# A change to a kernel

A Trainium2 kernel in raw Bass. Each change is traced through the code before it is run; then its result is given, and at the end why.

## The inputs

The reference program's inputs, by name, type and shape:

~~~text
x: float32 [8, 512, 256]
ctx_1024: float32 [8, 1024, 256]
g_xattn: float32 [1]
g_ffn: float32 [1]
L0_xattn_Wq: float32 [256, 512]
L0_xattn_Wk: float32 [256, 512]
L0_xattn_Wv: float32 [256, 512]
L0_xattn_Wo: float32 [512, 256]
L0_xattn_bo: float32 [256]
L0_ffn_router_weight: float32 [8, 256]
L0_ffn_ff_pre_act_weight: float32 [8, 1024, 256]
L0_ffn_gate_weight: float32 [8, 1024, 256]
L0_ffn_ff_post_act_weight: float32 [8, 256, 1024]
~~~

## The kernel

This version passes the check below. Parts that the changes do not touch are left out, as marked.

~~~python
from contextlib import ExitStack
import concourse.bass as bass
from concourse import mybir
from concourse.bass import ds
F32 = mybir.dt.float32
F32R = mybir.dt.float32r
BF16 = mybir.dt.bfloat16
I32 = mybir.dt.int32
U32 = mybir.dt.uint32
ALU = mybir.AluOpType
ACT = mybir.ActivationFunctionType
AX = mybir.AxisListType
P = 128
B, N, D = 8, 512, 256
M = 1024
H, DH = 8, 64
INNER = H * DH
T = B * N
KC = D // P
QT = N // P
KT = M // P
UNITS = H * QT
PAIRS = H // 2
SCALE = DH ** -0.5
LN_EPS = 1e-5
E = 8
GROUPS = P // E
GT = T // GROUPS
FF = 1024
FC = FF // P
EPS = 1.1920929e-07
CAPACITY = (T * 2 * 5 + 4 * E - 1) // (4 * E)
WEIGHT_BITS = 30
CHUNK = 256
ST = CHUNK // P
LEAST_CHUNKS = 3
MOST_CHUNKS = 2 * T // CHUNK + LEAST_CHUNKS * E
PAD = LEAST_CHUNKS * CHUNK
PIECE = 512
PIECES = 3 * KC * FF // PIECE
PER_WEIGHT = PIECES // 3
BEHIND = 3
ROWS = T + PAD
RW = D + 4
JOBS = {
# ... lines 46 to 70 left out
LN_STEPS = 6
GATE_STEPS = 27
RANK_STEPS = 5
CONSTS = 16
NEXT_FROM = 22
SLOT_OF = {job: u for u, jobs in JOBS.items() for job in jobs}
END_STEPS = 29
class Body:
    def __init__(self, b, prev, own, nxt, offset, before):
        self.b, self.prev, self.own, self.nxt, self.before = b, prev, own, nxt, before
# ... lines 81 to 99 left out
    def results(self, u):
        if u > 0:
            return self.steps[u - 1]
        return [(job, c - RING) for job, c in self.before.steps[-1]] if self.before else []
    def of(self, b):
        return Body(b, self.prev, self.own, self.nxt, self.offset, self.before)
    def place(self, job):
        if SLOT_OF[job] < NEXT_FROM:
            return self.where[job]
        return self.before.where[job] - RING
RING = Body(1, True, True, True, 0, None).end
START = Body(-1, False, False, True, RING, None)
FIRST = Body(0, False, True, True, START.end - RING, START)
MIDDLE = Body(1, True, True, True, FIRST.end - RING, None)
MIDDLE.before = MIDDLE
LAST = Body(B - 1, True, True, False, MIDDLE.end - RING, MIDDLE)
END = Body(B, True, False, False, LAST.end - RING, LAST)
assert RING % 2 == 0 and MIDDLE.end - RING == FIRST.end - RING
def at(b, per_batch, n):
    return b * per_batch + n
def until(eng, sem, value):
    if not isinstance(value, int) or value > 0:
        eng.wait_ge(sem, value)
def build(nc, x, ctx_t, g_attn, g_ffn, wq, wk, wv, wo, bo, rw_t, w1_t, wg_t, w2_t, out):
    lists = nc.dram_tensor("lists", (E * ROWS, RW), F32, kind="Internal").ap()
    weights_of = nc.dram_tensor("weights_of", (E * ROWS, 1), F32, kind="Internal").ap()
    with ExitStack() as ctx:
        def sem(name):
            return ctx.enter_context(nc.semaphore(name))
        def tile(where, name, shape, dt=F32):
            return where.enter_context(nc.sbuf_tensor(name, shape, dt))
        ident = tile(ctx, "ident", [P, P])
        tanh_g = tile(ctx, "tanh_g", [P, 2])
        assigned = tile(ctx, "assigned", [P, E, T // P])
        list_end = tile(ctx, "list_end", [P, E])
        expert_row = tile(ctx, "expert_row", [P, E])
        same_expert = tile(ctx, "same_expert", [P, P])
        before_it = tile(ctx, "before_it", [P, P])
# ... lines 138 to 156 left out
        x_sum = tile(attn, "x_sum", [P, QT, D])
        rows = tile(attn, "rows", [P, QT, RW])
        bias_o = tile(attn, "bias_o", [P, D])
        rw = tile(attn, "rw", [P, KC, E])
# ... lines 161 to 188 left out
        attn.close()
        moe = ExitStack()
        w_raw = [tile(moe, f"{n}_raw", [P, KC * FF]) for n in ("w1", "wg", "w2")]
        w_parts = [[[tile(moe, f"{n}_{part}{i}", [P, KC * FF], F32R) for n in ("w1", "wg", "w2")]
                    for part in "hl"] for i in range(2)]
        w_h, w_l = [parts[0] for parts in w_parts], [parts[1] for parts in w_parts]
        e_rows = tile(moe, "e_rows", [P, ST, RW])
        et_h = tile(moe, "et_h", [P, KC, CHUNK], F32R)
        et_l = tile(moe, "et_l", [P, KC, CHUNK], F32R)
        silu = tile(moe, "silu", [P, CHUNK])
        act_f = tile(moe, "act_f", [P, 2, CHUNK])
        act_h = tile(moe, "act_h", [P, FC, CHUNK], F32R)
        act_l = tile(moe, "act_l", [P, FC, CHUNK], F32R)
        y = tile(moe, "y", [P, ST, D])
        pad_rows = tile(moe, "pad_rows", [P, ST, RW])
        zeros = tile(moe, "zeros", [P, PAD // P, D])
        y_weight = tile(moe, "y_weight", [P, ST])
        next_token = tile(moe, "next_token", [P, ST])
        y_token = tile(moe, "y_token", [P, ST], U32)
        y_at = tile(moe, "y_at", [P, ST], U32)
        e_base = tile(moe, "e_base", [P, 1])
        by_expert = tile(moe, "by_expert", [P, GT])
        work = tile(moe, "work", [P, 5, GT])
        threshold = tile(moe, "threshold", [P, 1], I32)
        candidate = tile(moe, "candidate", [P, 1], I32)
        raised = tile(moe, "raised", [P, 1], I32)
        bit = tile(moe, "bit", [P, 1], I32)
        bit_f = tile(moe, "bit_f", [P, 1])
        counts = tile(moe, "counts", [P, 4])
        table_f = tile(moe, "table_f", [P, 3, E])
        table = tile(moe, "table", [P, 4, E], I32)
        moe.close()
        banks = ExitStack()
        scores = banks.enter_context(nc.psum_tensor("scores", [P, 2, M], F32))
        turned = banks.enter_context(nc.psum_tensor("turned", [P, KT, P], F32))
        ring = banks.enter_context(nc.psum_tensor("ring", [P, 2, 512], F32))
        banks.close()
        banks = ExitStack()
        ffn1 = banks.enter_context(nc.psum_tensor("ffn1", [P, 4, 2, CHUNK], F32))
        e_turned = banks.enter_context(nc.psum_tensor("e_turned", [P, KC, CHUNK], F32))
        ffn2 = banks.enter_context(nc.psum_tensor("ffn2", [P, ST, 512], F32))
        misc = banks.enter_context(nc.psum_tensor("misc", [P, 512], F32))
# ... lines 231 to 270 left out
        gathered = sem("gathered")
        search_seq = sem("search_seq")
        search_bits = sem("search_bits")
        counted = sem("counted")
        summed = sem("summed")
        masked = sem("masked")
        ranked = sem("ranked")
        kept = sem("kept")
        wsum_done = sem("wsum_done")
        table_done = sem("table_done")
        fw_done = sem("fw_done")
        fw_stored = sem("fw_stored")
        pads_ready = sem("pads_ready")
        pads_stored = sem("pads_stored")
        first_pads = sem("first_pads")
        w_loaded = [sem(f"w_loaded{i}") for i in range(3)]
        w_first_hi = sem("w_first_hi")
        w_hi = sem("w_hi")
        w_split = sem("w_split")
        rows_loaded = sem("rows_loaded")
        e_turned_done = sem("e_turned_done")
        et_hi = sem("et_hi")
        et_lo = sem("et_lo")
        ffn1_done = sem("ffn1_done")
        silu_done = sem("silu_done")
        act_done = sem("act_done")
# ... lines 297 to 305 left out
        added = sem("added")
        def alone(eng):
            eng.sem_inc(waited, 1)
        def wait_filled(eng, body, c):
            eng.wait_ge(filled, at(body.b, RING, c + 1))
        def wait_drained(eng, body, c):
            until(eng, drained[c % 2], at(body.b, RING // 2, c // 2 + 1))
        def wait_all_drained(eng, body, places):
            for bank in range(2):
                of_bank = [c for c in places if c % 2 == bank]
                if of_bank:
                    wait_drained(eng, body, max(of_bank))
        def batches(eng, run):
            run(START)
            run(FIRST)
            for b in range(1, B - 1):
                run(MIDDLE.of(b))
            run(LAST)
            run(END)
        def wait_hi(eng, kind, b, n):
            eng.wait_ge(hi_done[kind], at(b, hi_events[kind], n + 1))
        def of_batch(body, job, u):
            kind, i, j = job
            b = body.b
            if kind == "o":
                return (b - 1 if u < 5 else b), i
            if u >= NEXT_FROM:
                b = b + 1
            return b, {"q": i, "k": 2 * i + j, "v": 4 * i + j, "x": i}[kind]
        def load_w(eng, i, e):
            w = (w1_t, wg_t, w2_t)[i]
            k = w.shape[0] // E
            eng.dma_start(w_raw[i][:, :].rearrange("p (c n) -> p c n", c=k // P),
                          w[ds(e * k, k), :].rearrange("(c p) n -> p c n", p=P))\
                .then_inc(w_loaded[i], 16)
        def pad_lists(eng, half):
            eng.wait_ge(table_done, 1)
            with eng.Fori(half * E // 2, (half + 1) * E // 2) as e:
                n = eng.value_load(table[0:1, 2, ds(e, 1)], min_val=0, max_val=T)
                row = eng.snap(n + e * ROWS)
                eng.dma_start(lists[ds(row, CHUNK), :].rearrange("(q p) c -> p q c", p=P),
                              pad_rows[:, :, :]).then_inc(pads_stored, 16)
        block = ctx.enter_context(nc.Block())
        @block.sync
        def _(sp):
            def load_x(b, dst, s):
                sp.dma_start(dst[:, :, :], x[ds(b * N, N), :].rearrange("(q p) d -> p q d", p=P))\
                    .then_inc(s, 16)
            def load_ctx(b, half):
                src = ctx_t[ds(b * D, D), half * (M // 2):(half + 1) * (M // 2)]
                sp.dma_start(ctx_raw[:, :, :], src.rearrange("(c p) m -> p c m", p=P))\
                    .then_inc(ctx_loaded, 16)
            def store_sum(b):
                sp.dma_start(out[ds(b * N, N), :].rearrange("(q p) d -> p q d", p=P), x_sum[:, :, :])\
                    .then_inc(sum_stored, 16)
            def start():
                load_x(0, x_in, x_loaded)
                load_ctx(0, 0)
                for i, (w, dst) in enumerate(((wq, probs[:, 0, :]), (wk, probs[:, 1, :]),
                                              (wv, x_sum[:, :, :].rearrange("p q d -> p (q d)")))):
                    sp.dma_start(dst.rearrange("p (c n) -> p c n", c=KC),
                                 w.rearrange("(c p) n -> p c n", p=P)).then_inc(raw_loaded[i], 16)
                sp.dma_start(tanh_g[:, 0:1], g_attn.partition_broadcast(P)).then_inc(small_loaded, 16)
                sp.dma_start(tanh_g[:, 1:2], g_ffn.partition_broadcast(P)).then_inc(small_loaded, 16)
                sp.dma_start(bias_o[:, :], bo.partition_broadcast(P)).then_inc(small_loaded, 16)
                sp.dma_start(rw[:, :, :], rw_t.rearrange("(c p) e -> p c e", p=P))\
                    .then_inc(small_loaded, 16)
                sp.wait_ge(ctx_split, 1)
                load_ctx(0, 1)
                sp.wait_ge(consts, CONSTS)
                for e in range(E):
                    sp.dma_start(lists[e * ROWS + CHUNK:e * ROWS + PAD, :]
                                 .rearrange("(q p) c -> p q c", p=P), rows[:, 0:(LEAST_CHUNKS - 1) * ST, :])\
                        .then_inc(first_pads, 16)
            def load_wo():
                for half in range(2):
                    sp.wait_ge(weights_split, 3 + half)
                    for copy_ in range(2):
                        sp.dma_start(x_sum[copy_ * DH:(copy_ + 1) * DH, :, :],
                                     wo[half * (INNER // 2):(half + 1) * (INNER // 2), :]
                                     .rearrange("(h p) d -> p h d", p=DH))\
                            .then_inc(raw_loaded[3 + half], 16)
                sp.wait_ge(weights_split, 5)
            def run(body):
                b = body.b
                if body is START:
                    start()
                    return
                if body.nxt:
                    wait_filled(sp, body, body.place(("v", 0, 0)))
                    alone(sp)
                    load_x(b + 1, x_in, x_loaded)
                if body.prev:
                    wait_drained(sp, body, body.where[("w", 1, 3)])
                    alone(sp)
                    store_sum(b - 1)
                if body.prev:
                    sp.wait_ge(sum_stored, at(b, 16, 0))
                    alone(sp)
                    sp.wait_ge(normed[1], at(b, QT, 0))
                    alone(sp)
                else:
                    load_wo()
                if body.own:
                    load_x(b, x_sum, sum_loaded)
                if body.nxt:
                    sp.wait_ge(ctx_split, at(b, 2, 2))
                    alone(sp)
                    if body.prev:
                        wait_filled(sp, body, body.where[("l", 0, 0)])
                        alone(sp)
                    load_ctx(b + 1, 0)
                    sp.wait_ge(ctx_split, at(b, 2, 3))
                    alone(sp)
                    load_ctx(b + 1, 1)
                elif body.own:
                    wait_filled(sp, body, max(body.where[job] for job in
                                              (("q", 3, 0), ("k", 3, 1), ("v", 1, 3))))
                    alone(sp)
                    for i in range(3):
                        load_w(sp, i, 0)
            batches(sp, run)
            sp.wait_ge(pads_ready, 3)
            sp.wait_ge(w_split, PIECES)
            for i in range(3):
                load_w(sp, i, 1)
            pad_lists(sp, 0)
            sp.wait_ge(pads_stored, 16 * E)
            def load_rows(row):
                sp.dma_start(e_rows[:, :, :],
                             lists[ds(row, CHUNK), :].rearrange("(q p) c -> p q c", p=P))\
                    .then_inc(rows_loaded, 16)
            sp.wait_ge(listed, 16 * 2 * QT * B)
            def expert(e, reload):
                chunks = sp.value_load(table[0:1, 0, ds(e, 1)], min_val=LEAST_CHUNKS, max_val=T // CHUNK)
                before = sp.value_load(table[0:1, 1, ds(e, 1)], min_val=0, max_val=MOST_CHUNKS)
                with sp.Fori(0, chunks) as j:
                    free = sp.snap(before + j + 1)
                    row = sp.snap(e * ROWS + j * CHUNK)
                    sp.wait_ge(e_turned_done, free)
                    sp.wait_ge(token_seen, free)
                    alone(sp)
                    load_rows(row)
                if reload:
                    for i in range(3):
                        sp.wait_ge(w_split, at(e, PIECES, PIECES + PER_WEIGHT * (i + 1)))
                        alone(sp)
                        load_w(sp, i, e + 2)
            with sp.Fori(0, E - 2) as e:
                expert(e, True)
            with sp.Fori(E - 2, E) as e:
                expert(e, False)
            total = sp.value_load(table[0:1, 3, 0:1], min_val=LEAST_CHUNKS, max_val=MOST_CHUNKS)
            free = sp.snap(total + 1)
            all_added = sp.snap(total * (16 * ST) + 16 * ST)
            sp.wait_ge(e_turned_done, free)
            sp.wait_ge(token_seen, free)
            alone(sp)
            load_rows(0)
            sp.wait_ge(rows_loaded, 16)
            sp.wait_ge(added, all_added)
            alone(sp)
        @block.gpsimd
        def _(pool):
            def const(ins):
                ins.then_inc(consts, 1)
# ... lines 472 to 476 left out
            const(nc.gpsimd.memset(same_group[:, :], 0.0))
            const(nc.gpsimd.memset(rows[:, :, :], 0.0))
            const(nc.gpsimd.iota(rev[:, :], [[-1, E]], base=E, channel_multiplier=0,
                                 allow_small_or_imprecise_dtypes=True))
            const(nc.gpsimd.iota(token[:, :], [[P, QT]], base=0, channel_multiplier=1,
                                 allow_small_or_imprecise_dtypes=True))
            const(nc.gpsimd.iota(expert_row[:, :], [[ROWS, E]], base=0, channel_multiplier=0,
                                 allow_small_or_imprecise_dtypes=True))
            const(nc.gpsimd.iota(list_end[:, :], [[ROWS, E]], base=0, channel_multiplier=0,
                                 allow_small_or_imprecise_dtypes=True))
            pool.wait_ge(consts, 7)
            const(nc.gpsimd.iota(rows[:, :, D:D + 1], [[P, QT], [0, 1]], base=T + CHUNK,
                                 channel_multiplier=1, allow_small_or_imprecise_dtypes=True))
            const(nc.gpsimd.affine_select(out=ident[:, :], in_=ident[:, :], compare_op=ALU.is_equal,
                                          fill=0.0, base=0, pattern=[[-1, P]], channel_multiplier=1))
            const(nc.gpsimd.affine_select(out=earlier[:, :], in_=earlier[:, :],
                                          compare_op=ALU.is_gt, fill=0.0, base=0, pattern=[[1, P]],
                                          channel_multiplier=-1))
            grid = same_expert[:, :].rearrange("p (e c) -> p e c", e=E)
            const(nc.gpsimd.affine_select(out=grid, in_=grid, compare_op=ALU.is_ge, fill=0.0, base=0,
                                          pattern=[[-GROUPS, E], [0, GROUPS]], channel_multiplier=1))
            pool.wait_ge(consts, 15)
            const(nc.gpsimd.affine_select(out=grid, in_=grid, compare_op=ALU.is_ge, fill=0.0,
                                          base=GROUPS - 1, pattern=[[GROUPS, E], [0, GROUPS]],
                                          channel_multiplier=-1))
            def more_consts():
                nc.gpsimd.affine_select(out=before_it[:, :], in_=same_expert[:, :],
                                        compare_op=ALU.is_gt, fill=0.0, base=0, pattern=[[1, P]],
                                        channel_multiplier=-1).then_inc(more_done, 1)
                group = same_group[:, :].rearrange("p (e c) -> p e c", e=E)
                for k in range(E):
                    pool.wait_ge(more_done, 1 + k)
                    nc.gpsimd.affine_select(out=group, in_=group, compare_op=ALU.not_equal, fill=1.0,
                                            base=-GROUPS * k, pattern=[[0, E], [-1, GROUPS]],
                                            channel_multiplier=1).then_inc(more_done, 1)
            def split_ctx(b, half):
                part = slice(half * (M // 2), (half + 1) * (M // 2))
                pool.wait_ge(ctx_loaded, at(b, 32, 16 * (half + 1)))
                alone(pool)
                nc.gpsimd.tensor_scalar(ctx_h[:, :, part], ctx_raw[:, :, :], 1.0, 1.0,
                                        ALU.mult, ALU.mult).then_inc(ctx_hi, 1)
                pool.wait_ge(ctx_hi, at(b, 2, half + 1))
                nc.gpsimd.tensor_tensor(ctx_l[:, :, part], ctx_raw[:, :, :],
                                        ctx_h[:, :, part].bitcast(F32), ALU.subtract)\
                    .then_inc(ctx_split, 1)
            def make_pads():
                nc.gpsimd.memset(zeros[:, :, :], 0.0).then_inc(pads_ready, 1)
                nc.gpsimd.memset(pad_rows[:, :, :], 0.0).then_inc(pads_ready, 1)
                pool.wait_ge(pads_ready, 2)
                nc.gpsimd.iota(pad_rows[:, :, D:D + 1], [[P, ST], [0, 1]], base=T,
                               channel_multiplier=1, allow_small_or_imprecise_dtypes=True)\
                    .then_inc(pads_ready, 1)
            def power(which, b):
                pool.wait_ge(var_done[which], at(b, 1, 1))
                nc.gpsimd.tensor_tensor(norm[:, which, 1, :], norm[:, which, 0, :], minus_half[:, :],
                                        ALU.pow).then_inc(pow_done[which], 1)
            def normalise(which, b, src, dst):
                pool.wait_ge(ln_ready[which], at(b, 1, 1))
                alone(pool)
                for q in range(QT):
                    nc.gpsimd.tensor_scalar(dst[:, q, 0:D], src[:, q, :],
                                            norm[:, which, 4, q:q + 1], norm[:, which, 5, q:q + 1],
                                            ALU.mult, ALU.add).then_inc(normed[which], 1)
            def scatter(b, i):
                q, k = i // 2, i % 2
                if i == 0:
                    pool.wait_ge(list_row_done, at(b, 1, 1))
                    alone(pool)
                nc.gpsimd.indirect_dma_start(
                    lists[:, :], bass.IndirectOffsetOnAxis(ap=list_row[:, k, q:q + 1], axis=0),
                    rows[:, q, :], None).then_inc(listed, 16)
            def run(body):
                b = body.b
                for u in range(len(body.steps)):
                    if u % 2 == 0 and (body.own if u > 0 else body.prev):
                        pool.wait_ge(rec_done, at(b, UNITS // 2, u // 2))
                        alone(pool)
                        for n in (u - 2, u - 1):
                            k = n % 4
                            nc.gpsimd.tensor_scalar(probs[:, k, :], probs[:, k, :],
                                                    row_rec[:, k:k + 1], 1.0,
                                                    ALU.mult, ALU.mult).then_inc(scaled, 1)
                    if body is FIRST and u == 3:
                        more_consts()
                    if body is END and u == 13:
                        make_pads()
                    if body.prev:
                        if u == 8:
                            power(1, b - 1)
                        if u == 11:
                            pool.wait_ge(first_pads, 16 * E)
                            normalise(1, b - 1, x_sum, rows)
                        if body.own and u in (29, 30):
                            for k in range(QT):
                                scatter(b - 1, QT * (u - 29) + k)
                        if u == UNITS - 1:
                            pool.wait_ge(listed, at(b - 1, 16 * 2 * QT, 16 * 2 * QT))
                            alone(pool)
                    if body.own and u == 14:
                        pool.wait_ge(sum_loaded, at(b, 16, 16))
                        pool.wait_ge(bias_done, 1)
                        nc.gpsimd.tensor_tensor(
                            x_sum[:, :, :], x_sum[:, :, :],
                            bias_o[:, :].unsqueeze(1).to_broadcast([P, QT, D]), ALU.add)\
                            .then_inc(biased, 1)
                    if body.nxt:
# ... lines 583 to 587 left out
                            if body.own:
                                wait_filled(pool, body, max(body.where[job] for job in
                                                            (("k", 3, 1), ("v", 1, 3))))
                            split_ctx(b + 1, 0)
                        if u == 24:
                            split_ctx(b + 1, 1)
                if body is END:
                    for i in range(2 * QT):
                        scatter(b - 1, i)
            batches(pool, run)
            pool.wait_ge(listed, 16 * 2 * QT * B)
            pool.wait_ge(sum_stored, 16 * B)
            pool.wait_ge(pads_ready, 3)
            nc.gpsimd.dma_start(out[T:ROWS, :].rearrange("(q p) d -> p q d", p=P), zeros[:, :, :])\
                .then_inc(added, 16)
            nc.gpsimd.dma_start(weights_of.rearrange("(e t) o -> e (t o)", e=E)[:, T:ROWS],
                                zeros[0:E, 0:PAD // D, :].rearrange("p q d -> p (q d)"))\
                .then_inc(added, 16)
            pool.wait_ge(added, 16 * ST)
            pool.wait_ge(fw_stored, 16 * E)
            pool.wait_ge(pads_stored, 16 * E)
            def gather(g):
                pool.wait_ge(token_done, g + 1)
                alone(pool)
                for st in range(ST):
                    nc.gpsimd.indirect_dma_start(
                        y_weight[:, st:st + 1], None, weights_of[:, :],
                        bass.IndirectOffsetOnAxis(ap=y_at[:, st:st + 1], axis=0))\
                        .then_inc(weight_here, 16)
            def scatter_add(g):
                pool.wait_ge(added, g * (16 * ST) + 16 * ST)
                for st in range(ST):
                    pool.wait_ge(y_done[st], g + 2)
                    alone(pool)
                    nc.gpsimd.indirect_dma_start(
                        out[:, :], bass.IndirectOffsetOnAxis(ap=y_token[:, st:st + 1], axis=0),
                        y[:, st, :], None, compute_op=ALU.add).then_inc(added, 16)
            pool.wait_ge(table_done, 1)
            with pool.Fori(0, E) as e:
                chunks = pool.value_load(table[0:1, 0, ds(e, 1)], min_val=LEAST_CHUNKS,
                                         max_val=T // CHUNK)
                before = pool.value_load(table[0:1, 1, ds(e, 1)], min_val=0,
                                         max_val=MOST_CHUNKS)
                with pool.Fori(0, chunks) as j:
                    g = pool.snap(before + j)
                    gather(g)
                    scatter_add(g)
        def passes(out_, st, mv, start, stop):
            (sh, sl), (mh, ml) = st, mv
            nc.tensor.matmul(out_, sh, mh, start=start, stop=False)
            nc.tensor.matmul(out_, sh, ml, start=False, stop=False)
            return nc.tensor.matmul(out_, sl, mh, start=False, stop=stop)
        @block.tensor
        def _(pe):
# ... lines 642 to 644 left out
            def make_scores(body, u):
                b, pair, q = body.b, u // (2 * QT), u // 2 % QT
                buf, toks = pair % 2, slice(q * P, (q + 1) * P)
                if q == 0:
                    wait_all_drained(pe, body, [body.place(("q", pair, 0))] +
                                     [body.place(("k", pair, keys)) for keys in range(2)])
                until(pe, exp_done, at(b, UNITS, u))
                for n, (st, mv) in enumerate(((q_h, k_h), (q_h, k_l), (q_l, k_h))):
                    for half in range(2):
                        cols = slice(half * 512, (half + 1) * 512)
                        for ab in range(2):
                            head = slice(ab * DH, (ab + 1) * DH)
                            last = nc.tensor.matmul(scores[:, ab, cols], st[head, buf, toks],
                                                    mv[head, buf, cols], start=n == 0, stop=n == 2)
                            if n == 2 and half == 1:
                                last.then_inc(scores_done, 1)
            def turn(body, n):
                pe.wait_ge(scaled, at(body.b, UNITS, n + 1))
                for j in range(2):
                    until(pe, pt_lo, at(body.b, 2 * UNITS, 2 * n - 1 + j))
                    for kt in range(4 * j, 4 * j + 4):
                        last = nc.tensor.transpose(turned[:, kt, :],
                                                   probs[:, n % 4, kt * P:(kt + 1) * P], ident[:, :])
                    last.then_inc(turned_done, 1)
            def wait_for_job(body, u, what):
# ... lines 670 to 677 left out
                if kind == "w":
                    if body is FIRST and j == 0:
                        pe.wait_ge(weights_split, 5)
                    o = ("o", H * i + H // 2 + 1 + j // 2 * 2, 0)
# ... lines 682 to 684 left out
                if what in (("v", 0, 0), ("k", 0, 1)):
                    pe.wait_ge(ctx_split, at(b + 1, 2, 1 + j))
                    if body is START and kind == "v":
                        pe.wait_ge(weights_split, 3)
                if kind == "q" and i == 0:
                    reads = [body.where[("x", 0, 0)], body.where[("x", 1, 0)]]
                    if body is START:
                        pe.wait_ge(weights_split, 1)
                if kind == "h":
# ... lines 694 to 761 left out
            def run(body):
                for u, jobs in enumerate(body.steps):
                    if body.own and u % 2 == 0:
                        make_scores(body, u)
                    if body.prev if u < 2 else body.own:
                        turn(body, u - 2)
                    for what, c in jobs:
                        reads = wait_for_job(body, u, what)
                        wait_all_drained(pe, body, reads + [c - 2])
                        do_job(what, ring[:, c % 2, :])
# ... lines 772 to 779 left out
            pe.wait_ge(more_done, E + 1)
            pe.wait_ge(table_done, 1)
            turns = pe.value_load(table[0:1, 3, 1:2], min_val=1, max_val=WEIGHT_BITS)
            with pe.Fori(0, turns) as i:
                pe.wait_ge(counted, i + 1)
                nc.tensor.matmul(misc[:, 0:1], same_expert[:, :], counts[:, 0:1],
                                 start=True, stop=True).then_inc(summed, 1)
            pe.wait_ge(masked, 1)
            nc.tensor.matmul(misc[:, 0:1], same_expert[:, :], counts[:, 1:2], start=True, stop=True)
# ... lines 789 to 791 left out
            nc.tensor.matmul(misc[:, GT:2 * GT], same_group[:, :], work[:, 3, :],
                             start=True, stop=True).then_inc(wsum_done, 1)
            def turn_rows(loaded):
                pe.wait_ge(rows_loaded, loaded)
                for kc in range(KC):
                    for st in range(ST):
                        last = nc.tensor.transpose(e_turned[:, kc, st * P:(st + 1) * P],
                                                   e_rows[:, st, kc * P:(kc + 1) * P], ident[:, :])
                last.then_inc(e_turned_done, 1)
            def up(g, c, parity):
                pe.wait_ge(act_done, g * FC + c + 1)
                for i in range(2):
                    for kc in range(KC):
                        cols = slice(kc * FF + c * P, kc * FF + (c + 1) * P)
                        last = passes(ffn1[:, c % 4, i, :],
                                      (w_h[parity][i][:, cols], w_l[parity][i][:, cols]),
                                      (et_h[:, kc, :], et_l[:, kc, :]), kc == 0, kc == KC - 1)
                last.then_inc(ffn1_done, 1)
            def down(g, c, parity):
                pe.wait_ge(act_lo, g * FC + c + 1)
                for st in range(ST):
                    if c == 0:
                        pe.wait_ge(y_done[st], g + 1)
                    toks, cols = slice(st * P, (st + 1) * P), slice(c * D, (c + 1) * D)
                    last = passes(ffn2[:, st, 0:D], (act_h[:, c, toks], act_l[:, c, toks]),
                                  (w_h[parity][2][:, cols], w_l[parity][2][:, cols]),
                                  c == 0, c == FC - 1)
                    if c == FC - 1:
                        last.then_inc(ffn2_done, 1)
            def chunk(g, parity, follows):
                pe.wait_ge(et_lo, g + 1)
                for c in range(FC):
                    up(g, c, parity)
                    if c == 0 and follows:
                        down(g - 1, FC - 1, parity)
                    if c == FC - 2:
                        turn_rows(g * 16 + 32)
                    if c >= BEHIND:
                        down(g, c - BEHIND, parity)
                for c in range(FC - BEHIND, FC - 1):
                    down(g, c, parity)
            turn_rows(16)
            with pe.Fori(0, E // 2) as pair:
                for parity in range(2):
# ... lines 836 to 840 left out
                    with pe.Fori(1, chunks) as j:
                        chunk(pe.snap(before + j), parity, True)
                    down(pe.snap(before + chunks - 1), FC - 1, parity)
        @block.scalar
        def _(act):
            act.sem_inc(y_done[0], 1)
            def hi(dst, src):
                return nc.scalar.activation(dst, src, ACT.Copy)
            def split_raw(i, raw, dst, loads):
                act.wait_ge(raw_loaded[i], 16 * loads)
                hi(dst, raw).then_inc(raw_hi, 1)
# ... lines 852 to 876 left out
            def high_turned(b, n):
                toks = slice((n // 2 % 2) * P, (n // 2 % 2 + 1) * P)
                for j in range(2):
                    act.wait_ge(turned_done, at(b, 2 * UNITS, 2 * n + j + 1))
                    keys = slice(4 * j, 4 * j + 4)
                    hi(pt_h[:, n % 2, keys, toks], turned[:, keys, :]).then_inc(pt_hi, 1)
            def exponent(b, n):
                k = n % 4
                act.wait_ge(neg_done, at(b, UNITS, n + 1))
                nc.scalar.activation(probs[:, k, :], scores[:, n % 2, :], ACT.Exp,
                                     bias=neg_max[:, k:k + 1], accum_out=row_sum[:, k:k + 1])\
                    .then_inc(exp_done, 1)
            def run(body):
                b = body.b
                for u in range(len(body.steps)):
# ... lines 892 to 903 left out
                    if body.prev and u == 21:
                        wait_drained(act, body, body.where[("l", 0, 0)])
                        nc.scalar.activation(gate[:, 1, :, :], gate[:, 0, :, :], ACT.Exp)\
                            .then_inc(gate_exp, 1)
                    if body is END and u == 8:
                        wait_filled(act, body, body.where[("w", 1, 3)])
                        for i in range(3):
                            act.wait_ge(w_loaded[i], 16)
                            hi(w_h[0][i][:, :], w_raw[i][:, :]).then_inc(w_first_hi, 1)
                    if body is START and u in (19, 23):
                        flat = x_sum[:, :, :].rearrange("p q d -> p (q d)")
                        parts = (wq_h, probs[:, 0, :]), (wk_h, probs[:, 1, :]), (wv_h, flat)
                        for i in ((0,) if u == 19 else (1, 2)):
                            dst, raw = parts[i]
                            split_raw(i, raw, dst[:, :, :].rearrange("p c n -> p (c n)"), 1)
                    if body is FIRST and u in (5, 9):
                        half = (u - 5) // 4
                        part = slice(half * 4, half * 4 + 4)
                        act.wait_ge(raw_loaded[3 + half], 16 * 2)
                        hi(wo_x[DH:P, part, :], x_sum[DH:P, :, :])
                        hi(wo_h[:, part, :], x_sum[:, :, :]).then_inc(raw_hi, 1)
            act.wait_ge(small_loaded, 64)
            nc.scalar.activation(tanh_g[:, :], tanh_g[:, :], ACT.Tanh).then_inc(tanh_done, 1)
            batches(act, run)
            act.wait_ge(pads_ready, 3)
            pad_lists(act, 1)
            act.wait_ge(fw_done, 1)
            for e in range(E):
                act.dma_start(weights_of[e * ROWS:e * ROWS + T, :]
                              .rearrange("(c k) o -> c (k o)", k=GT),
                              by_expert[e * GROUPS:(e + 1) * GROUPS, :]).then_inc(fw_stored, 16)
            def finish(n):
                act.wait_ge(weight_here, n * (16 * ST))
                act.wait_ge(ffn2_done, n * ST)
                act.wait_ge(added, n * (16 * ST))
                nc.scalar.activation(y[:, 0, :], ffn2[:, 0, 0:D], ACT.Copy,
                                     scale=y_weight[:, 0:1]).then_inc(y_done[0], 1)
            def high_piece(e, parity, p):
                i, cols = p // PER_WEIGHT, slice(p % PER_WEIGHT * PIECE, (p % PER_WEIGHT + 1) * PIECE)
                if p % PER_WEIGHT == 0:
                    act.wait_ge(w_loaded[i], at(e, 16, 32))
                    alone(act)
                hi(w_h[1 - parity][i][:, cols], w_raw[i][:, cols]).then_inc(w_hi, 1)
            def chunk(g, follows, e=None, parity=None, pieces=()):
# ... lines 948 to 961 left out
            hi(et_h[:, :, :], e_turned[:, :, :]).then_inc(et_hi, 1)
            act.wait_ge(table_done, 1)
            def expert(e, parity, first, second):
                chunks = act.value_load(table[0:1, 0, ds(e, 1)], min_val=LEAST_CHUNKS,
                                        max_val=T // CHUNK)
                before = act.value_load(table[0:1, 1, ds(e, 1)], min_val=0, max_val=MOST_CHUNKS)
                chunk(act.snap(before + 0), False, e, parity, first)
                chunk(act.snap(before + 1), True, e, parity, second)
                with act.Fori(2, chunks) as j:
                    chunk(act.snap(before + j), True)
                finish(act.snap(before + chunks))
            first, second = range(PIECES // 2), range(PIECES // 2, PIECES)
            with act.Fori(0, E // 2 - 1) as pair:
                for parity in range(2):
                    expert(2 * pair + parity, parity, first, second)
# ... lines 977 to 979 left out
        def _(v):
# ... lines 981 to 983 left out
            def lo(dst, src, hi_part):
                return nc.vector.tensor_tensor(dst, src, hi_part.bitcast(F32), ALU.subtract)
            def split_raw(i, raw, dst, hi_part):
                v.wait_ge(raw_hi, i + 1)
                lo(dst, raw, hi_part).then_inc(weights_split, 1)
            def layer(which, b, src, part):
                var, y0, w0, w1, scale, shift = (norm[:, which, k, :] for k in range(6))
                def after(n):
                    v.wait_ge(ln_seq[which], at(b, LN_STEPS, n))
# ... lines 993 to 996 left out
                if part == 2:
                    after(2)
                    alone(v)
                    for q in range(QT):
                        last = nc.vector.bn_aggr(mean_var[:, which, q, :], stats[:, which, q, :])
# ... lines 1002 to 1022 left out
                def step(ins):
                    ins.then_inc(gate_seq, 1)
                def wide(t):
                    return t.unsqueeze(2).to_broadcast([P, QT, E])
                def twice(t):
                    return t.unsqueeze(1).to_broadcast([P, 2, QT])
# ... lines 1029 to 1089 left out
            def place_rows(body, c):
                b = body.b - 1
                def after(n):
                    v.wait_ge(rank_seq, at(b, RANK_STEPS, n))
                bank = ring[:, c % 2, :]
                wait_filled(v, body, c)
                nc.vector.tensor_tensor(gate[:, 7, :, :],
                                        bank[:, 0:QT * E].rearrange("p (q e) -> p q e", e=E),
                                        list_end[:, :].unsqueeze(1).to_broadcast([P, QT, E]),
                                        ALU.add).then_inc(rank_seq, 1)
                nc.vector.tensor_copy(rows[:, :, D], token[:, :]).then_inc(rank_seq, 1)
                after(2)
                nc.vector.tensor_tensor(list_end[:, :], list_end[:, :],
# ... lines 1103 to 1161 left out
            def highest(b, n):
                k = n % 4
                v.wait_ge(scores_done, at(b, UNITS, n + 1))
                nc.vector.tensor_reduce(
                    neg_max[:, k:k + 1], scores[:, n % 2, :].rearrange("p (a c) -> p a c", a=2),
                    AX.XY, ALU.max, negate=True).then_inc(neg_done, 1)
            def low_turned(b, n, j):
                keys, toks = slice(4 * j, 4 * j + 4), slice((n // 2 % 2) * P, (n // 2 % 2 + 1) * P)
                v.wait_ge(pt_hi, at(b, 2 * UNITS, 2 * n + j + 1))
                lo(pt_l[:, n % 2, keys, toks], turned[:, keys, :],
                   pt_h[:, n % 2, keys, toks]).then_inc(pt_lo, 1)
# ... lines 1173 to 1244 left out
            def own(ins):
                ins.then_inc(search_seq, 1)
# ... lines 1247 to 1270 left out
            nc.vector.tensor_tensor(table[:, 1, :], table_f[:, 1, :], table_f[:, 0, :], ALU.subtract)
            nc.vector.tensor_copy(table[:, 3, 0:1], table_f[:, 1, E - 1:E]).then_inc(table_done, 1)
            own(nc.vector.memset(threshold[:, :], 0))
            own(nc.vector.memset(bit_f[:, :], float(1 << (WEIGHT_BITS - 1))))
# ... lines 1275 to 1278 left out
            v.wait_ge(search_seq, 13)
            v.wait_ge(table_done, 1)
            turns = v.value_load(table[0:1, 3, 1:2], min_val=1, max_val=WEIGHT_BITS)
            with v.Fori(0, turns) as i:
                def after(n):
                    v.wait_ge(search_bits, i * 5 + n)
                def step(ins):
                    ins.then_inc(search_bits, 1)
# ... lines 1287 to 1331 left out
            def finish(n):
                v.wait_ge(weight_here, n * (16 * ST))
                v.wait_ge(ffn2_done, n * ST + 1)
                v.wait_ge(added, n * (16 * ST))
                nc.vector.tensor_scalar(y[:, 1, :], ffn2[:, 1, 0:D], y_weight[:, 1:2], None,
                                        ALU.mult).then_inc(y_done[1], 1)
            def see_tokens(loaded):
                v.wait_ge(rows_loaded, loaded)
                nc.vector.tensor_copy(next_token[:, :], e_rows[:, :, D]).then_inc(token_seen, 1)
            def low_rows(n):
                v.wait_ge(et_hi, n)
                lo(et_l[:, :, :], e_turned[:, :, :], et_h[:, :, :]).then_inc(et_lo, 1)
            def low_piece(e, parity, p):
                i, cols = p // PER_WEIGHT, slice(p % PER_WEIGHT * PIECE, (p % PER_WEIGHT + 1) * PIECE)
                v.wait_ge(w_hi, at(e, PIECES, p + 1))
                alone(v)
                lo(w_l[1 - parity][i][:, cols], w_raw[i][:, cols], w_h[1 - parity][i][:, cols])\
                    .then_inc(w_split, 1)
            def chunk(g, follows, e=None, parity=None, pieces=()):
                for c in range(FC):
# ... lines 1352 to 1362 left out
                    if c == 4:
                        v.wait_ge(added, g * (16 * ST) + 16 * ST)
                        v.wait_ge(token_seen, g + 2)
                        nc.vector.tensor_copy(y_token[:, :], next_token[:, :]).then_inc(token_copied, 1)
# ... lines 1367 to 1373 left out
            low_rows(1)
            v.wait_ge(table_done, 1)
            def expert(e, parity, first, second):
                chunks = v.value_load(table[0:1, 0, ds(e, 1)], min_val=LEAST_CHUNKS,
                                      max_val=T // CHUNK)
                before = v.value_load(table[0:1, 1, ds(e, 1)], min_val=0, max_val=MOST_CHUNKS)
                v.wait_ge(base_done, e + 1)
                chunk(v.snap(before + 0), False, e, parity, first)
                chunk(v.snap(before + 1), True, e, parity, second)
                with v.Fori(2, chunks) as j:
                    chunk(v.snap(before + j), True)
                finish(v.snap(before + chunks))
                nc.vector.tensor_scalar(e_base[:, :], e_base[:, :], float(ROWS), None, ALU.add)\
                    .then_inc(base_done, 1)
# ... lines 1388 to 1393 left out
def kernel(x, ctx_1024, g_xattn, g_ffn, L0_xattn_Wq, L0_xattn_Wk, L0_xattn_Wv, L0_xattn_Wo,
# ... lines 1395 to 1398 left out
    from concourse.bass_utils import run_bass_kernel_spmd
    def flat(a, rows):
        return np.ascontiguousarray(np.asarray(a)).reshape(rows, -1)
    def turned(a):
        return np.swapaxes(np.asarray(a), -1, -2)
# ... lines 1404 to 1415 left out
    args = {name: nc.dram_tensor(name, a.shape, mybir.dt.from_np(a.dtype), kind="ExternalInput").ap()
            for name, a in arrays.items()}
    out = nc.dram_tensor("out", (ROWS, D), F32, kind="ExternalOutput").ap()
# ... lines 1419 to 1422 left out
~~~

## The check

Each version is built for the chip and then run in the instruction-level simulator with its race detector on. The run must end, and the outputs must be finite and agree with the reference within bounds. A version can fail by a data race, a semaphore race, a deadlock, NaN or inf, wrong values, a read of memory that it has not written, or a refusal by the build. The simulator fills memory that was never written with NaN and refuses most reads of bytes that still belong to an earlier tile.

## Change 1, to the kernel above

~~~diff
--- before.py
+++ after.py
@@ -122,6 +122,7 @@
         eng.wait_ge(sem, value)
 def build(nc, x, ctx_t, g_attn, g_ffn, wq, wk, wv, wo, bo, rw_t, w1_t, wg_t, w2_t, out):
     lists = nc.dram_tensor("lists", (E * ROWS, RW), F32, kind="Internal").ap()
+    pads = nc.dram_tensor("pads", (N, RW), F32, kind="Internal").ap()
     weights_of = nc.dram_tensor("weights_of", (E * ROWS, 1), F32, kind="Internal").ap()
     with ExitStack() as ctx:
         def sem(name):
@@ -200,7 +201,6 @@
         act_h = tile(moe, "act_h", [P, FC, CHUNK], F32R)
         act_l = tile(moe, "act_l", [P, FC, CHUNK], F32R)
         y = tile(moe, "y", [P, ST, D])
-        pad_rows = tile(moe, "pad_rows", [P, ST, RW])
         zeros = tile(moe, "zeros", [P, PAD // P, D])
         y_weight = tile(moe, "y_weight", [P, ST])
         next_token = tile(moe, "next_token", [P, ST])
@@ -280,8 +280,8 @@
         table_done = sem("table_done")
         fw_done = sem("fw_done")
         fw_stored = sem("fw_stored")
-        pads_ready = sem("pads_ready")
-        pads_stored = sem("pads_stored")
+        zeros_ready = sem("zeros_ready")
+        lists_padded = sem("lists_padded")
         first_pads = sem("first_pads")
         w_loaded = [sem(f"w_loaded{i}") for i in range(3)]
         w_first_hi = sem("w_first_hi")
@@ -338,13 +338,6 @@
             eng.dma_start(w_raw[i][:, :].rearrange("p (c n) -> p c n", c=k // P),
                           w[ds(e * k, k), :].rearrange("(c p) n -> p c n", p=P))\
                 .then_inc(w_loaded[i], 16)
-        def pad_lists(eng, half):
-            eng.wait_ge(table_done, 1)
-            with eng.Fori(half * E // 2, (half + 1) * E // 2) as e:
-                n = eng.value_load(table[0:1, 2, ds(e, 1)], min_val=0, max_val=T)
-                row = eng.snap(n + e * ROWS)
-                eng.dma_start(lists[ds(row, CHUNK), :].rearrange("(q p) c -> p q c", p=P),
-                              pad_rows[:, :, :]).then_inc(pads_stored, 16)
         block = ctx.enter_context(nc.Block())
         @block.sync
         def _(sp):
@@ -373,10 +366,14 @@
                 sp.wait_ge(ctx_split, 1)
                 load_ctx(0, 1)
                 sp.wait_ge(consts, CONSTS)
-                for e in range(E):
-                    sp.dma_start(lists[e * ROWS + CHUNK:e * ROWS + PAD, :]
-                                 .rearrange("(q p) c -> p q c", p=P), rows[:, 0:(LEAST_CHUNKS - 1) * ST, :])\
-                        .then_inc(first_pads, 16)
+                sp.dma_start(pads.rearrange("(q p) c -> p q c", p=P), rows[:, :, :])\
+                    .then_inc(first_pads, 16)
+            def pad_lists(b):
+                part = lists.rearrange("(e r) c -> e r c", e=E)[:, b * N:(b + 1) * N, :]
+                until(sp, lists_padded, at(b, 16, 0))
+                alone(sp)
+                sp.dma_start(part, pads.unsqueeze(0).to_broadcast([E, N, RW]))\
+                    .then_inc(lists_padded, 16)
             def load_wo():
                 for half in range(2):
                     sp.wait_ge(weights_split, 3 + half)
@@ -408,6 +405,9 @@
                     load_wo()
                 if body.own:
                     load_x(b, x_sum, sum_loaded)
+                    if body is FIRST:
+                        sp.wait_ge(first_pads, 16)
+                    pad_lists(b)
                 if body.nxt:
                     sp.wait_ge(ctx_split, at(b, 2, 2))
                     alone(sp)
@@ -425,12 +425,10 @@
                     for i in range(3):
                         load_w(sp, i, 0)
             batches(sp, run)
-            sp.wait_ge(pads_ready, 3)
             sp.wait_ge(w_split, PIECES)
             for i in range(3):
                 load_w(sp, i, 1)
-            pad_lists(sp, 0)
-            sp.wait_ge(pads_stored, 16 * E)
+            sp.wait_ge(table_done, 1)
             def load_rows(row):
                 sp.dma_start(e_rows[:, :, :],
                              lists[ds(row, CHUNK), :].rearrange("(q p) c -> p q c", p=P))\
@@ -519,13 +517,6 @@
                 nc.gpsimd.tensor_tensor(ctx_l[:, :, part], ctx_raw[:, :, :],
                                         ctx_h[:, :, part].bitcast(F32), ALU.subtract)\
                     .then_inc(ctx_split, 1)
-            def make_pads():
-                nc.gpsimd.memset(zeros[:, :, :], 0.0).then_inc(pads_ready, 1)
-                nc.gpsimd.memset(pad_rows[:, :, :], 0.0).then_inc(pads_ready, 1)
-                pool.wait_ge(pads_ready, 2)
-                nc.gpsimd.iota(pad_rows[:, :, D:D + 1], [[P, ST], [0, 1]], base=T,
-                               channel_multiplier=1, allow_small_or_imprecise_dtypes=True)\
-                    .then_inc(pads_ready, 1)
             def power(which, b):
                 pool.wait_ge(var_done[which], at(b, 1, 1))
                 nc.gpsimd.tensor_tensor(norm[:, which, 1, :], norm[:, which, 0, :], minus_half[:, :],
@@ -541,6 +532,8 @@
                 q, k = i // 2, i % 2
                 if i == 0:
                     pool.wait_ge(list_row_done, at(b, 1, 1))
+                    alone(pool)
+                    pool.wait_ge(lists_padded, at(b, 16, 16))
                     alone(pool)
                 nc.gpsimd.indirect_dma_start(
                     lists[:, :], bass.IndirectOffsetOnAxis(ap=list_row[:, k, q:q + 1], axis=0),
@@ -559,12 +552,12 @@
                     if body is FIRST and u == 3:
                         more_consts()
                     if body is END and u == 13:
-                        make_pads()
+                        nc.gpsimd.memset(zeros[:, :, :], 0.0).then_inc(zeros_ready, 1)
                     if body.prev:
                         if u == 8:
                             power(1, b - 1)
                         if u == 11:
-                            pool.wait_ge(first_pads, 16 * E)
+                            pool.wait_ge(first_pads, 16)
                             normalise(1, b - 1, x_sum, rows)
                         if body.own and u in (29, 30):
                             for k in range(QT):
@@ -597,7 +590,7 @@
             batches(pool, run)
             pool.wait_ge(listed, 16 * 2 * QT * B)
             pool.wait_ge(sum_stored, 16 * B)
-            pool.wait_ge(pads_ready, 3)
+            pool.wait_ge(zeros_ready, 1)
             nc.gpsimd.dma_start(out[T:ROWS, :].rearrange("(q p) d -> p q d", p=P), zeros[:, :, :])\
                 .then_inc(added, 16)
             nc.gpsimd.dma_start(weights_of.rearrange("(e t) o -> e (t o)", e=E)[:, T:ROWS],
@@ -605,7 +598,6 @@
                 .then_inc(added, 16)
             pool.wait_ge(added, 16 * ST)
             pool.wait_ge(fw_stored, 16 * E)
-            pool.wait_ge(pads_stored, 16 * E)
             def gather(g):
                 pool.wait_ge(token_done, g + 1)
                 alone(pool)
@@ -925,8 +917,6 @@
             act.wait_ge(small_loaded, 64)
             nc.scalar.activation(tanh_g[:, :], tanh_g[:, :], ACT.Tanh).then_inc(tanh_done, 1)
             batches(act, run)
-            act.wait_ge(pads_ready, 3)
-            pad_lists(act, 1)
             act.wait_ge(fw_done, 1)
             for e in range(E):
                 act.dma_start(weights_of[e * ROWS:e * ROWS + T, :]
~~~

### Trace

1. Hunks in order.
 - New DRAM tensor `pads` (512, 260).
 - SBUF tile `pad_rows` goes (2·260·4 = 2080 B), so later `moe` tiles move down.
 - Semaphores `pads_ready`, `pads_stored` become `zeros_ready`, `lists_padded`.
 - The dynamic `pad_lists(eng, half)` goes.
 - SP stores `rows` to `pads` with one `first_pads` increment, and gets a static `pad_lists(b)`, a broadcast of `pads` into rows b·512 to (b+1)·512 of all eight lists.
 - SP calls it after `load_x(b, x_sum, ...)`, with a `first_pads` wait in FIRST.
 - SP's tail drops three waits/calls and waits on `table_done`.
 - Pool drops `make_pads`, adds a `lists_padded` wait in `scatter`, keeps a memset of `zeros`, waits `first_pads` 16 rather than 128, and drops the `pads_stored` wait.
 - Act drops its pad work.

2. Content of `pads`. `rows` is memset to 0, then column D gets `base=T + CHUNK` with pattern `[[P, QT], [0, 1]]`: 4352 + 128q + p, so 4352 to 4863. SP reads it after `sp.wait_ge(consts, CONSTS)`. The former slice `rows[:, 0:(LEAST_CHUNKS - 1) * ST, :]` was (3-1)·2 = 4 = QT slots, the same bytes. Row r of `pads` holds token 4352 + r. The largest is 4863 = ROWS-1, inside `out`.

3. Are pad tokens unique where a scatter-add needs it? The Trainium skill's DMA page says duplicate indices in one accumulating DMA lose additions, and that overlapping accumulates in flight do too. List position r now carries 4352 + (r mod 512). A chunk covers 256 aligned positions, so its pads are all different, over both `st` DMAs. The next chunk waits for `added` at g·32 + 32 first. Real tokens are below 4096. The old scheme used 4096 to 4351 for the pads at the end; leaving those unused is harmless because `out[T:ROWS]` is zeroed. The weights for all 768 pad tokens are zeroed through `[:, T:ROWS]`. Values hold.

4. Coverage. `pad_lists(b)` runs for own bodies: FIRST 0, MIDDLE 1 to 6, LAST 7. Rows 0 to 4095 of each list are written. Reads: `row = e * ROWS + j * CHUNK`, j at most 15, last row 15·256 + 255 = 4095. The least is 3 chunks, 768 rows. The final `load_rows(0)` reads rows 0 to 255. Rows 4096 to 4863 of a list stay unwritten and are never read.

5. Could a pad overwrite a scattered row? Scatter of batch 0 (in MIDDLE 1, u 29) waits `at(0, 16, 16)` = 16: pad 0 has landed. A list then holds at most 512 rows, positions 0 to 511. Pad 1 writes 512 to 1023 and may be in flight at the same time; the bytes differ. Batch 3 waits 64, so pads 0 to 3 are in; positions at most 2047; pad 4 starts at 2048. Batch 7 (END) waits 128; positions at most 4095, all pads done. The real bytes never meet unordered. A token names an expert at most once of its two choices, as the list capacity of T rows supposes; routing is unchanged and its lines are partly left out.

6. Would a detector that takes `lists[:, :]` as the whole target object to pad b beside scatter b-1? The printed lines do not show its granularity. The passing code issued `pad_lists` on SP and Act after `table_done`, with SP's `listed` wait only afterwards and none printed on Act. It also left two scatter-adds into `out[:, :]` in flight together. That suggests touched rows count, but a left-out vector wait on `listed` could have ordered the former. Some risk remains here.

7. `lists_padded` arithmetic. SP for b waits 16b before issuing, so DMA b is the only one in flight and the increments run 16b to 16b+16. Pool's wait for 16(b+1) needs DMA b in full, since DMA b+1 is issued only past that value. At b = 0 `until` skips the wait. The counts cannot be filled by a later DMA. `first_pads` now receives one DMA, 16; both waiters ask for 16.

8. `pads` read after write: FIRST waits `first_pads` 16 before pad 0, and later pads follow on the same issuing engine. The overwrite of `rows` by `normalise` at u 11 also waits 16. `rows[:, :, D]` in `place_rows` comes after gating of normalised rows; part of that chain is left out, but it does not change beyond this count.

9. Do list reads on SP follow all pads? SP itself never waits `lists_padded` 128. It waits `listed` 16·2·4·8 = 1024, which needs the eight scatters of batch 7, issued after pool saw 128. Closed through pool.

10. Deadlock. Besides the waits already ahead of it in SP's queue, pad b depends on pad b-1 and, for b = 0, on the store in `start()`. Neither waits on pool's later work. Pool in body b needs pad b-1, issued one body earlier. No cycle.

11. Removed waits.
 - SP: `value_load(table...)` still follows `table_done`. `load_w(i, 1)` still follows `w_split` at PIECES. `e_rows` is written after `listed` and `table_done`.
 - Act: its weight stores follow `fw_done`, and `act.wait_ge(table_done, 1)` still precedes its loads.
 - Pool: the gathers touch `weights_of`, guarded by `fw_stored` and `added`, not `lists`; `table_done` is still waited. `zeros_ready` 1 covers the single memset.

12. Moved tiles. The `moe` offset of `pad_rows` was 122880+2080+2048+2048+1024+2048+8192+8192+2048 = 150560. Old: `pad_rows` to 152640, `zeros` to 158784, then small tiles. New: `zeros` 150560 to 156704, inside the span pool already wrote at END u 13. The small tiles (`by_expert`, `work`, tables) now start at 156704, and 156704 to 158784 used to be `zeros`. Could they hit an attention tile still live? Pool overwrote that part at END u 13, so it was dead by then, and pool's waits before that point precede its `normed` increments at u 11, on which gating and hence the later vector writes depend. Above 158784 the vector engine's late tiles lay before too. The overlaid attention tiles are left out, so this rests on that chain. Space shrinks.

13. Operand legality. The new DMA is DRAM to DRAM, F32 both sides, on SP; destination [8, 512, 260], source with step 0 outermost, which the Trainium skill's DMA page allows for a source. Outer size 8 confines it to at most 8 engines: slow, legal. Even with one descriptor per 1040-byte row it would be about 4096 in all, far below 65,535 per engine. `unsqueeze` and `to_broadcast` are already used on access patterns, and the rearranged DRAM slice matches the form used for `weights_of`.

14. Weighing. No certain fault was found. The riskiest new access is pad b beside scatter b-1 in `lists`, closed by disjoint positions and `pool.wait_ge(lists_padded, at(b, 16, 16))`; a coarse detector would make it a data race. Next comes the overlay shift of step 12. The forecast is that the version passes.

Verdict before the run: it passes the check (chance of passing: 80 in 100).

### Result

The version passed the check. It also gave the right result on a Trainium2 chip.

## Why change 1 passed

A near version failed with a data race:

~~~text
RaceCondition: Single-core race (core 0)
READ(table) without proper synchronization with prior op WRITE(table) which is DVE instruction #1785, but this READ is only synchronized with DVE instructions through #1778.
Prior Instruction I-18816 : DVE TensorScalarPtr wait:S[search_seq]>=6 out=[dt.int32@table_set:[[32, 128], [1, 8]]] in=[dt.int32@table_set+24:[[32, 128], [1, 8]], 3] op0=AluOpType.max reverse0=False op1=AluOpType.bypass reverse1=False apply_transpose=False is_tensor_scalar_addr=False is_scalar_tensor_tensor=False is_tensor_tensor_scan=False negate_second_output=False  update:S[search_seq]++1
[cut]
~~~

From that version to this one:

~~~diff
--- before.py
+++ after.py
@@ -429,4 +429,5 @@
             for i in range(3):
                 load_w(sp, i, 1)
+            sp.wait_ge(table_done, 1)
             def load_rows(row):
                 sp.dma_start(e_rows[:, :, :],
~~~

The change removes `pad_lists(sp, 0)`, and with it `eng.wait_ge(table_done, 1)`. In the old kernel that was SP's only printed wait on `table_done` before `value_load(table[0:1, 0, ds(e, 1)], ...)`. The new `pad_lists(b)` is static and waits on nothing of `table`. The added `sp.wait_ge(table_done, 1)` takes over. The vector engine raises `table_done` on `nc.vector.tensor_copy(table[:, 3, 0:1], ...)`.

The near version lacks exactly that line. Its message has a READ(table) against DVE instruction #1785 (I-18816), a `max` writing 8 int32 columns at offset 0 of the tensor, so `table[:, 0, :]`. The read was ordered only through DVE #1778, seven instructions short. The message does not name the reader; likely it is SP's `value_load` of row 0, the one the differing line guards. SP's remaining waits, such as `w_split` at PIECES and `listed`, therefore do not cover the table write. The deciding rule, that a read must be ordered after another engine's write, comes from the message; the overview page also calls unsynced concurrent access a real hazard. The near version on a chip: not run.

The list data holds as well: pad b fills positions 512b to 512b+511, scatter b waits `at(b, 16, 16)`, and after batch b a list holds at most 512(b+1) rows (step 5), so no pad lands on a scattered row later.

The trace in hindsight. The forecast was right. Step 11 decided it: "`value_load(table...)` still follows `table_done`", which is the line the near version lacks. Step 14 nevertheless named the pad beside the scatter in `lists` as the riskiest access, not the table read.

The recount agrees: tokens 4352 to 4863, the `listed` total 16·2·4·8 = 1024, the old `pad_rows` offset 150560, and 8·512 = 4096 rows in the broadcast.

Step 6 reasoned about the detector's granularity by guess; the pass settles that it did not object to this pair. Steps 5, 8 and 12 rested partly on left-out lines (routing, gating, overlaid attention tiles). The passing run and the chip result leave no sign of a fault there.

To carry over. When a helper or block is deleted, list every wait it carried and check, for each engine that called it, whether a later read such as a `value_load` relied on that wait.
